# A change to a kernel

A Trainium2 kernel in Tile. Each change is traced through the code before it is run; then its result is given, and at the end why.

## The inputs

The reference program's inputs, by name, type and shape:

~~~text
x: float32 [32, 512, 512]
adj: int32 [512, 512]
L0_gnn_W: float32 [512, 256]
L0_gnn_a: float32 [2, 256, 1]
L1_gnn_Wq: float32 [512, 512]
L1_gnn_bq: float32 [512]
L1_gnn_Wk: float32 [512, 512]
L1_gnn_bk: float32 [512]
L1_gnn_Wv: float32 [512, 512]
L1_gnn_bv: float32 [512]
L1_gnn_Wo: float32 [512, 512]
L1_gnn_bo: float32 [512]
~~~

## The kernel

This version passes the check below.

~~~python
import math
from contextlib import ExitStack
import concourse.bass as bass
import concourse.tile as tile
from concourse import mybir
from concourse.masks import make_identity
from concourse._compat import with_exitstack
F32 = mybir.dt.float32
AF = mybir.ActivationFunctionType
ALU = mybir.AluOpType
P = 128
EPS = 1e-5
ALPHA = 0.2
NEG = -1000000000.0
MASKED = -1e30
MIN_INIT = 3e38
@with_exitstack
def kernel_body(
    ctx: ExitStack,
    tc: tile.TileContext,
    x: bass.AP,
    xt: bass.AP,
    adj: bass.AP,
    w: bass.AP,
    wt: bass.AP,
    a: bass.AP,
    wqt: bass.AP,
    wkt: bass.AP,
    wvt: bass.AP,
    wot: bass.AP,
    bq: bass.AP,
    bk: bass.AP,
    bv: bass.AP,
    bo: bass.AP,
    out: bass.AP,
):
    nc = tc.nc
    B, N, F = x.shape
    F1 = w.shape[1]
    H = 8
    D = F // H
    NB = N // P
    FC = F // P
    OC = F1 // P
    NP = H // 2
    SCALE = 1.0 / math.sqrt(D)
    assert math.frexp(SCALE)[0] == 0.5 and D == 64
    const = ctx.enter_context(tc.tile_pool(name="const", bufs=1))
    io = ctx.enter_context(tc.tile_pool(name="io", bufs=1))
    act = ctx.enter_context(tc.tile_pool(name="act", bufs=1))
    prob = ctx.enter_context(tc.tile_pool(name="prob", bufs=2))
    small = ctx.enter_context(tc.tile_pool(name="small", bufs=4))
    ps_s = ctx.enter_context(tc.tile_pool(name="ps_s", bufs=3, space=bass.MemoryType.PSUM))
    ps_t = ctx.enter_context(tc.tile_pool(name="ps_t", bufs=2, space=bass.MemoryType.PSUM))
    ps_m = ctx.enter_context(tc.tile_pool(name="ps_m", bufs=3, space=bass.MemoryType.PSUM))
    ident = const.tile([P, P], F32, name="ident")
    make_identity(nc, ident)
    eps = const.tile([P, 1], F32, name="eps")
    nc.gpsimd.memset(eps, EPS)
    w_sb = const.tile([P, FC, F1 + 1], F32, name="w_sb")
    wn_sb = const.tile([P, FC, P], F32, name="wn_sb")
    mask0 = const.tile([P, NB, N], F32, name="mask0")
    mask1 = const.tile([P, NB, N], F32, name="mask1")
    wq_sb = const.tile([P, FC, F], F32, name="wq_sb")
    wk_sb = const.tile([P, FC, F], F32, name="wk_sb")
    wv_sb = const.tile([P, FC, F], F32, name="wv_sb")
    wo_sb = const.tile([P, FC, F], F32, name="wo_sb")
    bq_sb = const.tile([P, FC], F32, name="bq_sb")
    bk_sb = const.tile([P, FC], F32, name="bk_sb")
    bv_sb = const.tile([P, F], F32, name="bv_sb")
    bo_sb = const.tile([P, F], F32, name="bo_sb")
    def load_x(b):
        xt_sb = io.tile([P, FC, N], F32, name=f"xt_{b}", tag="xt")
        nc.sync.dma_start(xt_sb, xt[b].rearrange("(c p) n -> p c n", p=P))
        x_sb = io.tile([P, NB, F], F32, name=f"x_{b}", tag="x")
        nc.sync.dma_start(x_sb, x[b].rearrange("(c p) f -> p c f", p=P))
        return xt_sb, x_sb
    nc.sync.dma_start(w_sb[:, :, :F1], w.rearrange("(c p) o -> p c o", p=P))
    loaded = {0: load_x(0)}
    wt_sb = prob.tile([P, OC, F], F32, name="wt_sb", tag="e", bufs=1)
    nc.scalar.dma_start(wt_sb, wt.rearrange("(c p) f -> p c f", p=P))
    a_sb = const.tile([P, OC, 2], F32, name="a_sb")
    nc.scalar.dma_start(a_sb, a)
    adj_sb = act.tile([P, NB, N], adj.dtype, name="adj_sb", tag="x1t")
    nc.scalar.dma_start(adj_sb, adj.rearrange("(c p) n -> p c n", p=P))
    for c in range(NB):
        nc.vector.tensor_scalar(
            mask0[:, c, :], adj_sb[:, c, :], -1.0, -NEG, ALU.add, ALU.mult
        )
        nc.vector.tensor_scalar(
            mask1[:, c, :], adj_sb[:, c, :], 0.0, MASKED, ALU.is_equal, ALU.mult
        )
    for dst, src in ((wq_sb, wqt), (wk_sb, wkt), (wv_sb, wvt), (wo_sb, wot)):
        nc.scalar.dma_start(dst, src.rearrange("(c p) d -> p c d", p=P))
    nc.gpsimd.dma_start(bq_sb, bq)
    nc.gpsimd.dma_start(bk_sb, bk)
    nc.gpsimd.dma_start(bv_sb, bv.partition_broadcast(P))
    nc.gpsimd.dma_start(bo_sb, bo.partition_broadcast(P))
    pa = ps_m.tile([P, FC, 2], F32, name="pa", tag="m")
    for c in range(FC):
        for o in range(OC):
            nc.tensor.matmul(
                pa[:, c, :],
                wt_sb[:, o, c * P : (c + 1) * P],
                a_sb[:, o, :],
                start=(o == 0),
                stop=(o == OC - 1),
            )
    nc.vector.tensor_copy(w_sb[:, :, F1 : F1 + 1], pa[:, :, 0:1])
    for c in range(FC):
        nc.vector.tensor_copy(wn_sb[:, c, :], pa[:, c, 1:2].to_broadcast([P, P]))
    def matmul_f(ps, lhs, rhs):
        for c in range(FC):
            nc.tensor.matmul(ps, lhs(c), rhs(c), start=(c == 0), stop=(c == FC - 1))
    def layernorm(z, name):
        stats = small.tile([P, NB, 6], F32, name=f"stats_{name}", tag="stats")
        mv = small.tile([P, NB, 2], F32, name=f"mv_{name}", tag="mv")
        for i in range(NB):
            nc.vector.bn_stats(stats[:, i, :], z[:, i, :])
            nc.vector.bn_aggr(mv[:, i, :], stats[:, i, :])
        rstd = small.tile([P, NB], F32, name=f"rstd_{name}", tag="rstd")
        nc.scalar.activation(rstd, mv[:, :, 1], AF.Sqrt, bias=eps)
        nc.vector.reciprocal(rstd, rstd)
        for i in range(NB):
            nc.vector.tensor_scalar(
                z[:, i, :],
                z[:, i, :],
                mv[:, i, 0:1],
                rstd[:, i : i + 1],
                ALU.subtract,
                ALU.mult,
            )
    def exp_rows(p, scores, mask, total, name):
        least = small.tile([P, 1], F32, name=f"least_{name}", tag="least")
        nc.vector.tensor_tensor_reduce(
            out=p,
            in0=scores,
            in1=mask,
            scale=-1.0,
            scalar=MIN_INIT,
            op0=ALU.add,
            op1=ALU.min,
            accum_out=least,
        )
        nc.scalar.activation(p, p, AF.Exp, bias=least, scale=-1.0, accum_out=total)
    def transpose_rows(dst, src, c, name, engine):
        pt = ps_t.tile([P, NB * P], F32, name=f"pt_{name}", tag="t")
        for i in range(NB):
            nc.tensor.transpose(
                pt[:, i * P : (i + 1) * P], src[:, i, c * P : (c + 1) * P], ident
            )
        if engine == "act":
            nc.scalar.copy(dst, pt)
        else:
            nc.vector.tensor_copy(dst, pt)
    st = {}
    def layer0_scores(b):
        xt_sb, x_sb = loaded[b]
        h_sb = act.tile([P, NB, F1 + 1], F32, name=f"h_{b}", tag="h")
        z = act.tile([P, NB, F], F32, name=f"x1_{b}", tag="x1")
        for i in range(NB):
            ph = ps_m.tile([P, F1 + 1], F32, name=f"ph_{b}_{i}", tag="m")
            matmul_f(
                ph, lambda c: xt_sb[:, c, i * P : (i + 1) * P], lambda c: w_sb[:, c, :]
            )
            nc.scalar.copy(h_sb[:, i, :], ph)
            nc.gpsimd.tensor_tensor(
                z[:, i, F1:], x_sb[:, i, F1:], h_sb[:, i, :F1], ALU.add
            )
        pn = ps_m.tile([P, N], F32, name=f"pn_{b}", tag="m")
        matmul_f(pn, lambda c: wn_sb[:, c, :], lambda c: xt_sb[:, c, :])
        e = prob.tile([P, NB, N], F32, name=f"e_{b}", tag="e", bufs=1)
        total = small.tile([P, NB], F32, name=f"tot0_{b}", tag="total", bufs=6)
        for i in range(NB):
            ei = e[:, i, :]
            nc.scalar.activation(ei, pn, AF.Identity, bias=h_sb[:, i, F1 : F1 + 1])
            nc.vector.scalar_tensor_tensor(ei, ei, ALPHA, ei, ALU.mult, ALU.max)
        for i in range(NB):
            exp_rows(e[:, i, :], e[:, i, :], mask0[:, i, :], total[:, i : i + 1], f"0_{b}_{i}")
        nc.vector.reciprocal(total, total)
        st["l0", b] = h_sb, z, e, total
    def layer0_values(b):
        x_sb = loaded.pop(b)[1]
        h_sb, z, e, total = st.pop(("l0", b))
        et = prob.tile([P, NB, N], F32, name=f"et_{b}", tag="pt")
        for j in range(NB):
            transpose_rows(et[:, j, :], e, j, f"e_{b}_{j}", "act" if j % 2 else "dve")
        for i in range(NB):
            po = ps_m.tile([P, F1], F32, name=f"po_{b}_{i}", tag="m")
            for j in range(NB):
                nc.tensor.matmul(
                    po,
                    et[:, j, i * P : (i + 1) * P],
                    h_sb[:, j, :F1],
                    start=(j == 0),
                    stop=(j == NB - 1),
                )
            nc.vector.scalar_tensor_tensor(
                z[:, i, :F1], po, total[:, i : i + 1], x_sb[:, i, :F1], ALU.mult, ALU.add
            )
        layernorm(z, f"0_{b}")
        if b + 1 < B:
            loaded[b + 1] = load_x(b + 1)
        res = act.tile([P, NB, F], F32, name=f"res_{b}", tag="res", bufs=2)
        for i in range(NB):
            nc.gpsimd.tensor_tensor(res[:, i, :], z[:, i, :], bo_sb, ALU.add)
        st["x1", b] = z
        st["res", b] = res
    def transpose_x1(b):
        z = st.pop(("x1", b))
        x1t = act.tile([P, FC, N], F32, name=f"x1t_{b}", tag="x1t")
        for c in range(FC):
            transpose_rows(x1t[:, c, :], z, c, f"x1_{b}_{c}", "act" if c % 2 else "dve")
        st["x1t", b] = x1t
    def project_qk(b, hp):
        x1t = st["x1t", b]
        cols = slice(hp * P, (hp + 1) * P)
        for what, w_t, bias in (("q", wq_sb, bq_sb), ("k", wk_sb, bk_sb)):
            ps = ps_m.tile([P, N], F32, name=f"p{what}_{b}_{hp}", tag="m")
            matmul_f(ps, lambda c: w_t[:, c, cols], lambda c: x1t[:, c, :])
            t = act.tile([P, N], F32, name=f"{what}_{b}_{hp}", tag=what, bufs=3)
            if what == "q":
                nc.vector.tensor_scalar(
                    t, ps, bias[:, hp : hp + 1], SCALE, ALU.add, ALU.mult
                )
            else:
                nc.scalar.activation(t, ps, AF.Identity, bias=bias[:, hp : hp + 1])
            st[what, b, hp] = t
    def project_v(b):
        x1t = st["x1t", b]
        v = act.tile([P, NB, F], F32, name=f"v_{b}", tag="v", bufs=2)
        for i in range(NB):
            ps = ps_m.tile([P, F], F32, name=f"pv_{b}_{i}", tag="m")
            matmul_f(
                ps, lambda c: x1t[:, c, i * P : (i + 1) * P], lambda c: wv_sb[:, c, :]
            )
            nc.vector.tensor_tensor(v[:, i, :], ps, bv_sb, ALU.add)
        st["v", b] = v
    def head_scores(b, hp):
        q, k = st.pop(("q", b, hp)), st.pop(("k", b, hp))
        heads = []
        for j in range(2):
            p = prob.tile([P, NB, N], F32, name=f"p_{b}_{hp}_{j}", tag="p", bufs=4)
            total = small.tile([P, NB], F32, name=f"tot_{b}_{hp}_{j}", tag="total", bufs=6)
            heads.append((p, total))
        for i in range(NB):
            for j, (p, total) in enumerate(heads):
                rows = slice(j * D, (j + 1) * D)
                ps = ps_s.tile([P, N], F32, name=f"ps_{b}_{hp}_{i}_{j}", tag="s")
                nc.tensor.matmul(
                    ps, q[rows, i * P : (i + 1) * P], k[rows, :], start=True, stop=True
                )
                exp_rows(
                    p[:, i, :], ps, mask1[:, i, :], total[:, i : i + 1], f"{b}_{hp}_{i}_{j}"
                )
        for p, total in heads:
            nc.vector.reciprocal(total, total)
            for i in range(NB):
                nc.vector.tensor_scalar(
                    p[:, i, :], p[:, i, :], total[:, i : i + 1], None, ALU.mult
                )
        st["p", b, hp] = [p for p, _ in heads]
    def head_values(b, hp):
        v = st["v", b]
        if hp == 0:
            st["ot", b] = act.tile([P, NP, N], F32, name=f"ot_{b}", tag="ot")
        pts = []
        for j, p in enumerate(st.pop(("p", b, hp))):
            pt = prob.tile([P, NB, N], F32, name=f"pt_{b}_{hp}_{j}", tag="pt")
            for c in range(NB):
                transpose_rows(
                    pt[:, c, :], p, c, f"p_{b}_{hp}_{j}_{c}", "act" if c % 2 else "dve"
                )
            pts.append(pt)
        po = ps_m.tile([P, N], F32, name=f"pav_{b}_{hp}", tag="m")
        for j, pt in enumerate(pts):
            head = 2 * hp + j
            for c in range(NB):
                nc.tensor.matmul(
                    po[j * D : (j + 1) * D, :],
                    v[:, c, head * D : (head + 1) * D],
                    pt[:, c, :],
                    start=(c == 0),
                    stop=(c == NB - 1),
                )
        nc.scalar.copy(st["ot", b][:, hp, :], po)
    def finish(b):
        ot, res = st.pop(("ot", b)), st.pop(("res", b))
        for i in range(NB):
            ps = ps_m.tile([P, F], F32, name=f"pf_{b}_{i}", tag="m")
            matmul_f(
                ps, lambda c: ot[:, c, i * P : (i + 1) * P], lambda c: wo_sb[:, c, :]
            )
            nc.vector.tensor_tensor(res[:, i, :], ps, res[:, i, :], ALU.add)
        layernorm(res, f"1_{b}")
        nc.sync.dma_start(out[b].rearrange("(c p) f -> p c f", p=P), res)
    layer0_scores(0)
    layer0_values(0)
    transpose_x1(0)
    project_v(0)
    project_qk(0, 0)
    before = None
    for b in range(B):
        more = b + 1 < B
        for hp in range(NP):
            head_scores(b, hp)
            if hp + 1 < NP:
                project_qk(b, hp + 1)
            if before is not None:
                head_values(*before)
            before = (b, hp)
            if hp == 0 and b > 0:
                finish(b - 1)
            if more:
                if hp == 0:
                    layer0_scores(b + 1)
                elif hp == 1:
                    layer0_values(b + 1)
                elif hp == 2:
                    transpose_x1(b + 1)
                else:
                    project_v(b + 1)
                    project_qk(b + 1, 0)
    head_values(*before)
    finish(B - 1)
def kernel(
    x,
    adj,
    L0_gnn_W,
    L0_gnn_a,
    L1_gnn_Wq,
    L1_gnn_bq,
    L1_gnn_Wk,
    L1_gnn_bk,
    L1_gnn_Wv,
    L1_gnn_bv,
    L1_gnn_Wo,
    L1_gnn_bo,
):
    import numpy as np
    import concourse.bacc as bacc
    from concourse.bass_utils import run_bass_kernel_spmd
    x, adj, W, a, Wq, bq, Wk, bk, Wv, bv, Wo, bo = (
        np.asarray(v)
        for v in (
            x, adj, L0_gnn_W, L0_gnn_a, L1_gnn_Wq, L1_gnn_bq, L1_gnn_Wk, L1_gnn_bk,
            L1_gnn_Wv, L1_gnn_bv, L1_gnn_Wo, L1_gnn_bo,
        )
    )
    laid_out = {
        "x": x,
        "xt": x.transpose(0, 2, 1),
        "adj": adj,
        "w": W,
        "wt": W.T,
        "a": a.reshape(2, -1, P).transpose(2, 1, 0),
        "wqt": Wq.T,
        "wkt": Wk.T,
        "wvt": Wv.T,
        "wot": Wo.T,
        "bq": bq.reshape(-1, P).T,
        "bk": bk.reshape(-1, P).T,
        "bv": bv,
        "bo": bo,
    }
    nc = bacc.Bacc("TRN2", target_bir_lowering=False, num_devices=1)
    arrays, args = {}, []
    for name, v in laid_out.items():
        v = np.ascontiguousarray(v)
        arrays[f"in_{name}_dram"] = v
        args.append(
            nc.dram_tensor(
                f"in_{name}_dram", v.shape, mybir.dt.from_np(v.dtype), kind="ExternalInput"
            ).ap()
        )
    args.append(nc.dram_tensor("out_0_dram", x.shape, F32, kind="ExternalOutput").ap())
    with tile.TileContext(nc) as tc:
        kernel_body(tc, *args)
    r = run_bass_kernel_spmd(nc, [arrays], core_ids=[0])
    return r.results[0]["out_0_dram"]
~~~

## The check

Each version is built for the chip and then run in the instruction-level simulator with its race detector on. The run must end, and the outputs must be finite and agree with the reference within bounds. A version can fail by a data race, a semaphore race, a deadlock, NaN or inf, wrong values, a read of memory that it has not written, or a refusal by the build. The simulator fills memory that was never written with NaN and refuses most reads of bytes that still belong to an earlier tile. Tile gives a tile its slot at its first write; tiles of one tag take their slots in the order in which the code first writes them, while other ready work may be reordered; a deadlock over slots is found when the kernel is built.

## Change 1, to the kernel above

~~~diff
--- before.py
+++ after.py
@@ -6,9 +6,11 @@
 from concourse.masks import make_identity
 from concourse._compat import with_exitstack
 F32 = mybir.dt.float32
+BF16 = mybir.dt.bfloat16
 AF = mybir.ActivationFunctionType
 ALU = mybir.AluOpType
 P = 128
+G = 32
 EPS = 1e-5
 ALPHA = 0.2
 NEG = -1000000000.0
@@ -35,6 +37,9 @@
     out: bass.AP,
 ):
     nc = tc.nc
+    def _prelu(out, in_, bias):
+        nc.scalar.activation(out, in_, AF.Identity, bias=bias)
+        nc.vector.scalar_tensor_tensor(out, out, ALPHA, out, ALU.mult, ALU.max)
     B, N, F = x.shape
     F1 = w.shape[1]
     H = 8
@@ -50,52 +55,74 @@
     act = ctx.enter_context(tc.tile_pool(name="act", bufs=1))
     prob = ctx.enter_context(tc.tile_pool(name="prob", bufs=2))
     small = ctx.enter_context(tc.tile_pool(name="small", bufs=4))
-    ps_s = ctx.enter_context(tc.tile_pool(name="ps_s", bufs=3, space=bass.MemoryType.PSUM))
-    ps_t = ctx.enter_context(tc.tile_pool(name="ps_t", bufs=2, space=bass.MemoryType.PSUM))
-    ps_m = ctx.enter_context(tc.tile_pool(name="ps_m", bufs=3, space=bass.MemoryType.PSUM))
+    dram = ctx.enter_context(tc.tile_pool(name="dram", bufs=2, space=bass.MemoryType.DRAM))
+    ps_s = ctx.enter_context(tc.tile_pool(name="ps_s", bufs=4, space=bass.MemoryType.PSUM))
+    ps_m = ctx.enter_context(tc.tile_pool(name="ps_m", bufs=4, space=bass.MemoryType.PSUM))
+    ctx.enter_context(tc.manual_schedule(engines={mybir.EngineType.PE}))
     ident = const.tile([P, P], F32, name="ident")
     make_identity(nc, ident)
     eps = const.tile([P, 1], F32, name="eps")
     nc.gpsimd.memset(eps, EPS)
-    w_sb = const.tile([P, FC, F1 + 1], F32, name="w_sb")
-    wn_sb = const.tile([P, FC, P], F32, name="wn_sb")
-    mask0 = const.tile([P, NB, N], F32, name="mask0")
-    mask1 = const.tile([P, NB, N], F32, name="mask1")
+    w_sb = const.tile([P, FC, 2 + F1], F32, name="w_sb")
+    mask0 = const.tile([P, NB, N], BF16, name="mask0")
+    mask0t = const.tile([P, NB, N], BF16, name="mask0t")
+    mask1 = const.tile([P, NB, N], BF16, name="mask1")
     wq_sb = const.tile([P, FC, F], F32, name="wq_sb")
     wk_sb = const.tile([P, FC, F], F32, name="wk_sb")
     wv_sb = const.tile([P, FC, F], F32, name="wv_sb")
     wo_sb = const.tile([P, FC, F], F32, name="wo_sb")
     bq_sb = const.tile([P, FC], F32, name="bq_sb")
+    bqs_sb = const.tile([P, FC], F32, name="bqs_sb")
     bk_sb = const.tile([P, FC], F32, name="bk_sb")
-    bv_sb = const.tile([P, F], F32, name="bv_sb")
+    bv_sb = const.tile([P, FC], F32, name="bv_sb")
     bo_sb = const.tile([P, F], F32, name="bo_sb")
-    def load_x(b):
+    st = {}
+    def load_xt(b):
         xt_sb = io.tile([P, FC, N], F32, name=f"xt_{b}", tag="xt")
         nc.sync.dma_start(xt_sb, xt[b].rearrange("(c p) n -> p c n", p=P))
-        x_sb = io.tile([P, NB, F], F32, name=f"x_{b}", tag="x")
+        st["xt", b] = xt_sb
+    def load_x(b):
+        x_sb = io.tile([P, NB, F], F32, name=f"x_{b}", tag="x", bufs=3)
         nc.sync.dma_start(x_sb, x[b].rearrange("(c p) f -> p c f", p=P))
-        return xt_sb, x_sb
-    nc.sync.dma_start(w_sb[:, :, :F1], w.rearrange("(c p) o -> p c o", p=P))
-    loaded = {0: load_x(0)}
-    wt_sb = prob.tile([P, OC, F], F32, name="wt_sb", tag="e", bufs=1)
+        st["x1", b] = x_sb
+    nc.sync.dma_start(w_sb[:, :, 2:], w.rearrange("(c p) o -> p c o", p=P))
+    load_xt(0)
+    load_x(0)
+    wt_sb = prob.tile([P, OC, F], F32, name="wt_sb", tag="pt", bufs=1)
     nc.scalar.dma_start(wt_sb, wt.rearrange("(c p) f -> p c f", p=P))
     a_sb = const.tile([P, OC, 2], F32, name="a_sb")
     nc.scalar.dma_start(a_sb, a)
-    adj_sb = act.tile([P, NB, N], adj.dtype, name="adj_sb", tag="x1t")
+    adj_sb = prob.tile([P, NB, N], adj.dtype, name="adj_sb", tag="t", bufs=2)
     nc.scalar.dma_start(adj_sb, adj.rearrange("(c p) n -> p c n", p=P))
+    adjp_sb = prob.tile([P, NB, N], adj.dtype, name="adjp_sb", tag="t", bufs=2)
+    for g in range(4):
+        nc.scalar.dma_start(
+            adjp_sb[g * G : (g + 1) * G],
+            adj[g * P : (g + 1) * P].rearrange("(i q) n -> q i n", q=G),
+        )
+    maskf = prob.tile([P, NB, N], F32, name="maskf", tag="et", bufs=1)
     for c in range(NB):
         nc.vector.tensor_scalar(
-            mask0[:, c, :], adj_sb[:, c, :], -1.0, -NEG, ALU.add, ALU.mult
-        )
+            maskf[:, c, :], adj_sb[:, c, :], -1.0, -NEG, ALU.add, ALU.mult
+        )
+        nc.vector.tensor_copy(mask0[:, c, :], maskf[:, c, :])
+    for c in range(NB):
         nc.vector.tensor_scalar(
-            mask1[:, c, :], adj_sb[:, c, :], 0.0, MASKED, ALU.is_equal, ALU.mult
-        )
-    for dst, src in ((wq_sb, wqt), (wk_sb, wkt), (wv_sb, wvt), (wo_sb, wot)):
+            mask1[:, c, :].rearrange("p (g i q) -> p i g q", g=4, i=NB),
+            adjp_sb[:, c, :].rearrange("p (i g q) -> p i g q", g=4, i=NB),
+            0.0,
+            MASKED,
+            ALU.is_equal,
+            ALU.mult,
+        )
+    for dst, src in ((wv_sb, wvt), (wq_sb, wqt), (wk_sb, wkt), (wo_sb, wot)):
         nc.scalar.dma_start(dst, src.rearrange("(c p) d -> p c d", p=P))
     nc.gpsimd.dma_start(bq_sb, bq)
     nc.gpsimd.dma_start(bk_sb, bk)
-    nc.gpsimd.dma_start(bv_sb, bv.partition_broadcast(P))
+    with nc.allow_non_contiguous_dma(reason="512 numbers, once"):
+        nc.gpsimd.dma_start(bv_sb, bv.rearrange("(c p) -> p c", p=P))
     nc.gpsimd.dma_start(bo_sb, bo.partition_broadcast(P))
+    nc.vector.tensor_scalar(bqs_sb, bq_sb, SCALE, None, ALU.mult)
     pa = ps_m.tile([P, FC, 2], F32, name="pa", tag="m")
     for c in range(FC):
         for o in range(OC):
@@ -106,12 +133,19 @@
                 start=(o == 0),
                 stop=(o == OC - 1),
             )
-    nc.vector.tensor_copy(w_sb[:, :, F1 : F1 + 1], pa[:, :, 0:1])
-    for c in range(FC):
-        nc.vector.tensor_copy(wn_sb[:, c, :], pa[:, c, 1:2].to_broadcast([P, P]))
+    nc.vector.tensor_copy(w_sb[:, :, :2], pa)
+    for j in range(NB):
+        pm = ps_m.tile([P, N], F32, name=f"pm_{j}", tag="m")
+        for i in range(NB):
+            nc.tensor.transpose(
+                pm[:, i * P : (i + 1) * P], maskf[:, i, j * P : (j + 1) * P], ident
+            )
+        nc.scalar.copy(mask0t[:, j, :], pm)
     def matmul_f(ps, lhs, rhs):
         for c in range(FC):
             nc.tensor.matmul(ps, lhs(c), rhs(c), start=(c == 0), stop=(c == FC - 1))
+    def psum(name):
+        return ps_m.tile([P, N], F32, name=name, tag="m")
     def layernorm(z, name):
         stats = small.tile([P, NB, 6], F32, name=f"stats_{name}", tag="stats")
         mv = small.tile([P, NB, 2], F32, name=f"mv_{name}", tag="mv")
@@ -130,10 +164,9 @@
                 ALU.subtract,
                 ALU.mult,
             )
-    def exp_rows(p, scores, mask, total, name):
-        least = small.tile([P, 1], F32, name=f"least_{name}", tag="least")
+    def minus_max(out, scores, mask, least):
         nc.vector.tensor_tensor_reduce(
-            out=p,
+            out=out,
             in0=scores,
             in1=mask,
             scale=-1.0,
@@ -142,187 +175,259 @@
             op1=ALU.min,
             accum_out=least,
         )
-        nc.scalar.activation(p, p, AF.Exp, bias=least, scale=-1.0, accum_out=total)
-    def transpose_rows(dst, src, c, name, engine):
-        pt = ps_t.tile([P, NB * P], F32, name=f"pt_{name}", tag="t")
-        for i in range(NB):
-            nc.tensor.transpose(
-                pt[:, i * P : (i + 1) * P], src[:, i, c * P : (c + 1) * P], ident
-            )
-        if engine == "act":
-            nc.scalar.copy(dst, pt)
-        else:
-            nc.vector.tensor_copy(dst, pt)
-    st = {}
-    def layer0_scores(b):
-        xt_sb, x_sb = loaded[b]
-        h_sb = act.tile([P, NB, F1 + 1], F32, name=f"h_{b}", tag="h")
-        z = act.tile([P, NB, F], F32, name=f"x1_{b}", tag="x1")
-        for i in range(NB):
-            ph = ps_m.tile([P, F1 + 1], F32, name=f"ph_{b}_{i}", tag="m")
-            matmul_f(
-                ph, lambda c: xt_sb[:, c, i * P : (i + 1) * P], lambda c: w_sb[:, c, :]
-            )
-            nc.scalar.copy(h_sb[:, i, :], ph)
-            nc.gpsimd.tensor_tensor(
-                z[:, i, F1:], x_sb[:, i, F1:], h_sb[:, i, :F1], ALU.add
-            )
-        pn = ps_m.tile([P, N], F32, name=f"pn_{b}", tag="m")
-        matmul_f(pn, lambda c: wn_sb[:, c, :], lambda c: xt_sb[:, c, :])
-        e = prob.tile([P, NB, N], F32, name=f"e_{b}", tag="e", bufs=1)
-        total = small.tile([P, NB], F32, name=f"tot0_{b}", tag="total", bufs=6)
-        for i in range(NB):
-            ei = e[:, i, :]
-            nc.scalar.activation(ei, pn, AF.Identity, bias=h_sb[:, i, F1 : F1 + 1])
-            nc.vector.scalar_tensor_tensor(ei, ei, ALPHA, ei, ALU.mult, ALU.max)
-        for i in range(NB):
-            exp_rows(e[:, i, :], e[:, i, :], mask0[:, i, :], total[:, i : i + 1], f"0_{b}_{i}")
-        nc.vector.reciprocal(total, total)
-        st["l0", b] = h_sb, z, e, total
-    def layer0_values(b):
-        x_sb = loaded.pop(b)[1]
-        h_sb, z, e, total = st.pop(("l0", b))
-        et = prob.tile([P, NB, N], F32, name=f"et_{b}", tag="pt")
+    def transpose_blocks(t, i, src):
+        nc.vector.transpose(
+            t[:, :, :, i, :].rearrange("p r c q -> p c r q"),
+            src.rearrange("p (c r k) -> p c r k", r=4, k=G),
+        )
+    def move_one(dst, t):
+        for g in range(4):
+            for r in range(4):
+                nc.sync.dma_start(
+                    dst[r * G : (r + 1) * G, g], t[g * G : (g + 1) * G, r]
+                )
+    def move_pair(dst, t):
+        for g in range(4):
+            for r in range(4):
+                nc.sync.dma_start(
+                    dst[r * G : (r + 1) * G, g], t[g * G : (g + 1) * G, r]
+                )
+    def l0_project(b, i):
+        if i == 0:
+            h_sb = act.tile([P, NB, F1 + 3], F32, name=f"h_{b}", tag="h")
+            nc.gpsimd.memset(h_sb[:, :, F1 + 2 :], 1.0)
+            st["h", b] = h_sb
+        xt_sb, h_sb, z = st["xt", b], st["h", b], st["x1", b]
+        ph = ps_m.tile([P, 2 + F1], F32, name=f"ph_{b}_{i}", tag="m")
+        matmul_f(ph, lambda c: xt_sb[:, c, i * P : (i + 1) * P], lambda c: w_sb[:, c, :])
+        nc.scalar.copy(h_sb[:, i, : F1 + 2], ph)
+        nc.gpsimd.tensor_tensor(
+            z[:, i, F1:], z[:, i, F1:], h_sb[:, i, 2 : F1 + 2], ALU.add
+        )
+    def l0_maxima(b):
+        h_sb = st["h", b]
+        d = dram.tile([P, NB, 2], F32, name=f"d_att_{b}", tag="datt")
+        nc.sync.dma_start(d, h_sb[:, :, :2])
+        rows = io.tile([P, 3, N], F32, name=f"rows_{b}", tag="xt")
+        row = rows[:, :2].rearrange("p a (n i k) -> p (a n) i k", i=NB, k=2)
+        nc.gpsimd.dma_start(row, d.partition_broadcast(P))
+        least = small.tile([P, NB], F32, name=f"least0_{b}", tag="least0", bufs=2)
+        for i in range(NB):
+            e = prob.tile([P, N], F32, name=f"e_{b}_{i}", tag="p", bufs=6)
+            _prelu(e.rearrange('p (i n) -> p i n', i=NB), row[:, :, :, 1].rearrange('p n i -> p i n'), h_sb[:, i, 0:1])
+            minus_max(e, e, mask0[:, i, :], least[:, i : i + 1])
+        dl = dram.tile([P, NB], F32, name=f"d_least_{b}", tag="dleast")
+        nc.sync.dma_start(dl, least)
+        et = prob.tile([P, NB, N], F32, name=f"et_{b}", tag="et", bufs=1)
         for j in range(NB):
-            transpose_rows(et[:, j, :], e, j, f"e_{b}_{j}", "act" if j % 2 else "dve")
-        for i in range(NB):
-            po = ps_m.tile([P, F1], F32, name=f"po_{b}_{i}", tag="m")
-            for j in range(NB):
-                nc.tensor.matmul(
-                    po,
-                    et[:, j, i * P : (i + 1) * P],
-                    h_sb[:, j, :F1],
-                    start=(j == 0),
-                    stop=(j == NB - 1),
-                )
-            nc.vector.scalar_tensor_tensor(
-                z[:, i, :F1], po, total[:, i : i + 1], x_sb[:, i, :F1], ALU.mult, ALU.add
-            )
+            _prelu(et[:, j, :].rearrange('p (i n) -> p i n', i=NB), row[:, :, :, 0].rearrange('p n i -> p i n'), h_sb[:, j, 1:2])
+            nc.gpsimd.tensor_tensor(et[:, j, :], et[:, j, :], mask0t[:, j, :], ALU.add)
+        st["l0", b] = et, dl, rows
+    def l0_weights(b):
+        et, dl, rows = st["l0", b]
+        row = rows[:, 2].rearrange("p (n i) -> p n i", i=NB)
+        nc.gpsimd.dma_start(row, dl.partition_broadcast(P))
+        for j in range(NB):
+            e = et[:, j, :].rearrange("p (i n) -> p i n", i=NB)
+            nc.vector.tensor_tensor(e, e, row.rearrange("p n i -> p i n"), ALU.add)
+            nc.scalar.activation(et[:, j, :], et[:, j, :], AF.Exp)
+    def l0_values(b, i):
+        h_sb, z = st["h", b], st["x1", b]
+        et = st["l0", b][0]
+        po = ps_m.tile([P, F1 + 1], F32, name=f"po_{b}_{i}", tag="m")
+        for j in range(NB):
+            nc.tensor.matmul(
+                po,
+                et[:, j, i * P : (i + 1) * P],
+                h_sb[:, j, 2:],
+                start=(j == 0),
+                stop=(j == NB - 1),
+            )
+        inv = small.tile([P, 1], F32, name=f"inv0_{b}_{i}", tag="inv0", bufs=2)
+        nc.vector.reciprocal(inv, po[:, F1:])
+        nc.vector.scalar_tensor_tensor(
+            z[:, i, :F1], po[:, :F1], inv, z[:, i, :F1], ALU.mult, ALU.add
+        )
+    def l0_end(b):
+        z = st["x1", b]
         layernorm(z, f"0_{b}")
-        if b + 1 < B:
-            loaded[b + 1] = load_x(b + 1)
-        res = act.tile([P, NB, F], F32, name=f"res_{b}", tag="res", bufs=2)
-        for i in range(NB):
-            nc.gpsimd.tensor_tensor(res[:, i, :], z[:, i, :], bo_sb, ALU.add)
-        st["x1", b] = z
-        st["res", b] = res
-    def transpose_x1(b):
-        z = st.pop(("x1", b))
-        x1t = act.tile([P, FC, N], F32, name=f"x1t_{b}", tag="x1t")
-        for c in range(FC):
-            transpose_rows(x1t[:, c, :], z, c, f"x1_{b}_{c}", "act" if c % 2 else "dve")
+        t = prob.tile([P, 4, FC, NB, G], F32, name=f"x1t_b_{b}", tag="et", bufs=1)
+        for i in range(NB):
+            transpose_blocks(t, i, z[:, i, :])
+        x1t = act.tile([P, 4, FC, NB, G], F32, name=f"x1t_{b}", tag="x1t", bufs=2)
+        move_one(x1t, t)
         st["x1t", b] = x1t
-    def project_qk(b, hp):
+        for i in range(NB):
+            nc.gpsimd.tensor_tensor(z[:, i, :], z[:, i, :], bo_sb, ALU.add)
+    def project(b, hp, what):
         x1t = st["x1t", b]
         cols = slice(hp * P, (hp + 1) * P)
-        for what, w_t, bias in (("q", wq_sb, bq_sb), ("k", wk_sb, bk_sb)):
-            ps = ps_m.tile([P, N], F32, name=f"p{what}_{b}_{hp}", tag="m")
-            matmul_f(ps, lambda c: w_t[:, c, cols], lambda c: x1t[:, c, :])
-            t = act.tile([P, N], F32, name=f"{what}_{b}_{hp}", tag=what, bufs=3)
-            if what == "q":
-                nc.vector.tensor_scalar(
-                    t, ps, bias[:, hp : hp + 1], SCALE, ALU.add, ALU.mult
+        w_t = wq_sb if what == "q" else wk_sb
+        ps = psum(f"p{what}_{b}_{hp}")
+        matmul_f(
+            ps,
+            lambda c: w_t[:, c, cols],
+            lambda c: x1t[:, :, c].rearrange("p g i q -> p g (i q)"),
+        )
+        t = act.tile([P, N], F32, name=f"{what}_{b}_{hp}", tag=what, bufs=2)
+        if what == "q":
+            nc.scalar.activation(
+                t, ps, AF.Identity, bias=bqs_sb[:, hp : hp + 1], scale=SCALE
+            )
+        else:
+            nc.scalar.activation(t, ps, AF.Identity, bias=bk_sb[:, hp : hp + 1])
+        st[what, b, hp] = t
+    def project_v(b, i):
+        x1t = st["x1t", b]
+        v = act.tile([P, F], F32, name=f"v_{b}_{i}", tag="v", bufs=6)
+        ps = psum(f"pv_{b}_{i}")
+        matmul_f(
+            ps,
+            lambda c: x1t[:, i, c].rearrange("p i q -> p (i q)"),
+            lambda c: wv_sb[:, c, :],
+        )
+        nc.scalar.copy(v, ps)
+        st["v", b, i] = v
+    def head_scores(b, hp, i):
+        q, k = st["q", b, hp], st["k", b, hp]
+        if i == 0:
+            st["t", b, hp] = prob.tile(
+                [P, 4, 2, FC, NB, G], F32, name=f"t_{b}_{hp}", tag="t", bufs=2
+            )
+            st["tot", b, hp] = small.tile(
+                [P, 2, NB], F32, name=f"tot_{b}_{hp}", tag="total", bufs=3
+            )
+        t, total = st["t", b, hp], st["tot", b, hp]
+        pss = []
+        for j in range(2):
+            rows = slice(j * D, (j + 1) * D)
+            ps = ps_s.tile([P, N], F32, name=f"ps_{b}_{hp}_{i}_{j}", tag="s")
+            nc.tensor.matmul(
+                ps, q[rows, i * P : (i + 1) * P], k[rows, :], start=True, stop=True
+            )
+            pss.append(ps)
+        pp = []
+        for j in range(2):
+            name = f"{b}_{hp}_{i}_{j}"
+            p = prob.tile([P, N], F32, name=f"p_{name}", tag="p", bufs=6)
+            least = small.tile([P, 1], F32, name=f"least_{name}", tag="least", bufs=6)
+            minus_max(p, pss[j], mask1[:, i, :], least)
+            nc.scalar.activation(
+                p, p, AF.Exp, bias=least, scale=-1.0, accum_out=total[:, j, i : i + 1]
+            )
+            pp.append(p)
+        for j in range(2):
+            transpose_blocks(t[:, :, j], i, pp[j])
+        if i == NB - 1:
+            nc.vector.reciprocal(total, total)
+            d = dram.tile([2, P, NB], F32, name=f"d_tot_{b}_{hp}", tag="dtot")
+            nc.sync.dma_start(d.rearrange("j p i -> p j i"), total)
+            inv = act.tile([P, P, NB], F32, name=f"inv_{b}_{hp}", tag="row", bufs=2)
+            for j in range(2):
+                nc.gpsimd.dma_start(
+                    inv[j * D : (j + 1) * D], d[j].partition_broadcast(D)
                 )
-            else:
-                nc.scalar.activation(t, ps, AF.Identity, bias=bias[:, hp : hp + 1])
-            st[what, b, hp] = t
-    def project_v(b):
-        x1t = st["x1t", b]
-        v = act.tile([P, NB, F], F32, name=f"v_{b}", tag="v", bufs=2)
-        for i in range(NB):
-            ps = ps_m.tile([P, F], F32, name=f"pv_{b}_{i}", tag="m")
-            matmul_f(
-                ps, lambda c: x1t[:, c, i * P : (i + 1) * P], lambda c: wv_sb[:, c, :]
-            )
-            nc.vector.tensor_tensor(v[:, i, :], ps, bv_sb, ALU.add)
-        st["v", b] = v
-    def head_scores(b, hp):
-        q, k = st.pop(("q", b, hp)), st.pop(("k", b, hp))
-        heads = []
-        for j in range(2):
-            p = prob.tile([P, NB, N], F32, name=f"p_{b}_{hp}_{j}", tag="p", bufs=4)
-            total = small.tile([P, NB], F32, name=f"tot_{b}_{hp}_{j}", tag="total", bufs=6)
-            heads.append((p, total))
-        for i in range(NB):
-            for j, (p, total) in enumerate(heads):
-                rows = slice(j * D, (j + 1) * D)
-                ps = ps_s.tile([P, N], F32, name=f"ps_{b}_{hp}_{i}_{j}", tag="s")
-                nc.tensor.matmul(
-                    ps, q[rows, i * P : (i + 1) * P], k[rows, :], start=True, stop=True
-                )
-                exp_rows(
-                    p[:, i, :], ps, mask1[:, i, :], total[:, i : i + 1], f"{b}_{hp}_{i}_{j}"
-                )
-        for p, total in heads:
-            nc.vector.reciprocal(total, total)
-            for i in range(NB):
-                nc.vector.tensor_scalar(
-                    p[:, i, :], p[:, i, :], total[:, i : i + 1], None, ALU.mult
-                )
-        st["p", b, hp] = [p for p, _ in heads]
+            st["inv", b, hp] = inv
+            pt = prob.tile([P, 4, 2, FC, NB, G], F32, name=f"pt_{b}_{hp}", tag="pt", bufs=1)
+            move_pair(pt, st.pop(("t", b, hp)))
+            st["pt", b, hp] = pt
     def head_values(b, hp):
-        v = st["v", b]
-        if hp == 0:
-            st["ot", b] = act.tile([P, NP, N], F32, name=f"ot_{b}", tag="ot")
-        pts = []
-        for j, p in enumerate(st.pop(("p", b, hp))):
-            pt = prob.tile([P, NB, N], F32, name=f"pt_{b}_{hp}_{j}", tag="pt")
-            for c in range(NB):
-                transpose_rows(
-                    pt[:, c, :], p, c, f"p_{b}_{hp}_{j}_{c}", "act" if c % 2 else "dve"
-                )
-            pts.append(pt)
-        po = ps_m.tile([P, N], F32, name=f"pav_{b}_{hp}", tag="m")
-        for j, pt in enumerate(pts):
-            head = 2 * hp + j
-            for c in range(NB):
+        pt, inv = st.pop(("pt", b, hp)), st.pop(("inv", b, hp))
+        po = psum(f"pav_{b}_{hp}")
+        for c in range(NB):
+            for j in range(2):
+                head = 2 * hp + j
                 nc.tensor.matmul(
                     po[j * D : (j + 1) * D, :],
-                    v[:, c, head * D : (head + 1) * D],
-                    pt[:, c, :],
+                    st["v", b, c][:, head * D : (head + 1) * D],
+                    pt[:, :, j, c, :, :].rearrange("p g i q -> p g (i q)"),
                     start=(c == 0),
                     stop=(c == NB - 1),
                 )
-        nc.scalar.copy(st["ot", b][:, hp, :], po)
-    def finish(b):
-        ot, res = st.pop(("ot", b)), st.pop(("res", b))
-        for i in range(NB):
-            ps = ps_m.tile([P, F], F32, name=f"pf_{b}_{i}", tag="m")
-            matmul_f(
-                ps, lambda c: ot[:, c, i * P : (i + 1) * P], lambda c: wo_sb[:, c, :]
-            )
-            nc.vector.tensor_tensor(res[:, i, :], ps, res[:, i, :], ALU.add)
-        layernorm(res, f"1_{b}")
-        nc.sync.dma_start(out[b].rearrange("(c p) f -> p c f", p=P), res)
-    layer0_scores(0)
-    layer0_values(0)
-    transpose_x1(0)
-    project_v(0)
-    project_qk(0, 0)
+        ot = act.tile([P, N], F32, name=f"ot_{b}_{hp}", tag="ot", bufs=5)
+        nc.vector.tensor_tensor(
+            ot.rearrange("p (g i q) -> p g i q", g=4, i=NB),
+            po.rearrange("p (g i q) -> p g i q", g=4, i=NB),
+            inv.rearrange("p (g q) i -> p g i q", g=4),
+            ALU.mult,
+        )
+        st["ot", b, hp] = ot
+    def finish(b, i):
+        z = st["x1", b]
+        ps = psum(f"pf_{b}_{i}")
+        matmul_f(
+            ps, lambda c: st["ot", b, c][:, i * P : (i + 1) * P], lambda c: wo_sb[:, c, :]
+        )
+        nc.vector.tensor_tensor(z[:, i, :], ps, z[:, i, :], ALU.add)
+        if i == NB - 1:
+            layernorm(z, f"1_{b}")
+            nc.sync.dma_start(out[b].rearrange("(c p) f -> p c f", p=P), z)
+    def qk(b, hp):
+        project(b, hp, "q")
+        project(b, hp, "k")
+    for i in range(NB):
+        l0_project(0, i)
+    load_x(1)
+    l0_maxima(0)
+    pb = psum("pb")
+    matmul_f(pb, lambda c: bv_sb[:, c : c + 1].to_broadcast([P, P]), lambda c: wo_sb[:, c, :])
+    nc.vector.tensor_tensor(bo_sb, pb, bo_sb, ALU.add)
+    l0_weights(0)
+    load_xt(1)
+    for i in range(NB):
+        l0_values(0, i)
+    l0_end(0)
+    qk(0, 0)
+    project_v(0, 0)
+    project_v(0, 1)
     before = None
     for b in range(B):
         more = b + 1 < B
         for hp in range(NP):
-            head_scores(b, hp)
-            if hp + 1 < NP:
-                project_qk(b, hp + 1)
+            head_scores(b, hp, 0)
+            head_scores(b, hp, 1)
+            if hp == 0 and more:
+                for i in range(NB):
+                    l0_project(b + 1, i)
+                l0_maxima(b + 1)
+            elif hp == 1:
+                project_v(b, 3)
+                if b + 2 < B:
+                    load_xt(b + 2)
+                if more:
+                    for i in range(NB):
+                        l0_values(b + 1, i)
+            elif hp == 2 and b > 0:
+                for i in range(1, NB):
+                    finish(b - 1, i)
+            elif hp == 3 and more:
+                qk(b + 1, 0)
+            head_scores(b, hp, 2)
+            head_scores(b, hp, 3)
             if before is not None:
                 head_values(*before)
             before = (b, hp)
-            if hp == 0 and b > 0:
-                finish(b - 1)
-            if more:
-                if hp == 0:
-                    layer0_scores(b + 1)
-                elif hp == 1:
-                    layer0_values(b + 1)
-                elif hp == 2:
-                    transpose_x1(b + 1)
-                else:
-                    project_v(b + 1)
-                    project_qk(b + 1, 0)
+            if hp == 0:
+                qk(b, 1)
+                if more:
+                    l0_weights(b + 1)
+                project_v(b, 2)
+            elif hp == 1:
+                if more:
+                    l0_end(b + 1)
+                qk(b, 2)
+                if b > 0:
+                    finish(b - 1, 0)
+            elif hp == 2:
+                qk(b, 3)
+                if b + 2 < B:
+                    load_x(b + 2)
+            elif more:
+                project_v(b + 1, 0)
+                project_v(b + 1, 1)
     head_values(*before)
-    finish(B - 1)
+    for i in range(NB):
+        finish(B - 1, i)
 def kernel(
     x,
     adj,
~~~

### Trace

1. Hunks in order.
- Constants: adds `BF16` and `G = 32`; adds `_prelu`, an ACT Identity followed by a DVE max.
- Pools: `ps_t` goes, `ps_s` and `ps_m` take 4 banks each, a DRAM pool appears, PE gets `manual_schedule`.
- Constant tiles: bf16 masks, `w_sb` with 2+F1 columns, `bqs_sb`, and `bv_sb` as [P,FC].
- Loads: split into `load_xt` (tag xt, 1 slot) and `load_x` (tag x, 3). Setup tiles move to tags pt, t and et. `adjp_sb` is a row-permuted adj.
- Layer 0: transposed weights are built directly, with maxima passed through DRAM. A ones column gives the sum.
- Layer 1: 32x32 DVE transposes plus partition-moving DMAs. The reciprocals go through DRAM to `inv`. `bv` is folded into `bo_sb`.
- The main loop is interleaved anew.

2. Space. The code implies F=2*F1; NP=4 heads pairs with D=64 give F=512, F1=256. The four-way reshapes give N=512.
- const: 512+32+4128+12288+32768+128+2048+32 = 51936.
- io: 8192+24576 = 32768.
- act: h 4160, x1t 16384, q and k 8192, v 12288, row 4096, ot 10240 = 55360.
- prob: pt 16384, t 32768, et 8192, p 12288 = 69632.
- small: 384+128+128+64+64+96+192 = 1056.
- The sum is 210752 bytes against about 208 KiB; about 2,100 remain. PSUM is 4+4 = 8 banks. Both fit.

3. Does the DVE transpose plus move give x1 transposed? Block (g; c,r) yields `t[g*32+k, r, c, i, q]` = x1[token i*128+g*32+q, feature c*128+r*32+k]. This matches the Trainium skill's VectorE page: only 32x32 blocks are transposed. `dst[r*G:(r+1)*G, g] <- t[g*G:(g+1)*G, r]` puts feature r*32+k on its partition. All 16 (g,r) pairs run, so every byte of `x1t` is written. Columns of q and k are at g*128+i*32+q for token i*128+g*32+q.

4. Does `mask1` follow that permutation? Query block i, partition a*32+q is token a*128+i*32+q. `adjp_sb[g*G...]` from `"(i q) n -> q i n"` holds row g*128+i*32+q at partition g*32+q, block i: equal. The columns are written through `(g i q) -> i g q` from `(i g q)`: equal as well.

5. Values. After the pair move, `pt[r*32+k, g, j, c, i, q]` has key position c*128+r*32+k. `project_v(b,c)` uses `x1t[:, c, chunk]`, whose output partition m is position c*128+m: the same key. Its output column g*128+i*32+q is a query at partition g*32+q of block i, hence token g*128+i*32+q, natural order. `inv` as `"p (g q) i -> p g i q"` picks total[g*32+q, i], the right divisor. `finish` therefore reads natural rows.

6. The folded bias: the weights sum to 1 after `inv`, so bv@Wo is a constant row. `pb` sums bv[k]*wot[k,f] over four chunks and is added to `bo_sb` before `l0_end(0)` reads it. The zero-step stationary operand stays on dim 0 partitions with a free step of 0; the skill names no rule against it.

7. Layer 0. `pa` gives columns 0 (a0) and 1 (a1). `d` is [p,i,k]; `row` merges a (512) and n (64 steps of 8) into 128, then i, k. Maxima use neighbour `row[...,1]` with bias `h[...,0:1]`. The transposed side uses `row[...,0]` with bias `h[...,1:2]`. Both produce the same fp32 sum, and `mask0`/`mask0t` round the same maskf to bf16. `least` is -max, and `rows[:,2]` is read as (n i), matching dl. `h_sb[:, :, F1+2:]` is memset to 1, so `po[:, F1:]` is the sum. Is any byte of h unwritten? Columns 0..257 come from the copy and 258 from the memset: none.

8. PSUM in `head_values`: j=0 and j=1 groups interleave in one bank, both with start at c=0. j=0 writes partitions 0-63, j=1 writes 64-127. By the Trainium skill's PSUM page a first matmul clears bits only in the quadrants it writes, so neither clears the other. Head scores use two row tiles but two separate banks. Each output spans at most 512 fp32.

9. Slot deadlock on tag pt, bufs=1? `head_scores(b,hp,3)` writes the new pt before `head_values(*before)` reads the old one in code order. The old readers need v, the old pt and a bank, never the new pt. PE in code order runs scores (0,1), then values (0,0); the move of pt(0,1) waits for those and blocks no PE instruction before them. t(0,2) needs t(0,0) freed, whose move needed only wt_sb freed. t(0,3) needs t(0,1), whose move waits on values (0,0), issued at the end of hp=1. At b=1, hp=0 the new move waits on values (0,3), issued the same trip. No cycle.

10. Other tags.
- v, 6 slots: v(0,0..3), v(1,0), v(1,1), then v(1,2) reuses v(0,0), last read by values (0,3), issued just before it. v(b,3) is made in hp=1 before values (b,0).
- ot, 5 slots: ot(1,0) is the fifth. ot(1,1) comes after `finish(0,1..3)` at hp=2.
- x, 3 slots: `load_x(3)` at b=1, hp=2 follows finish(0,3).
- xt, 1 slot: xt_0, rows_0, xt_1 after `l0_weights(0)`, rows_1, xt_2 at hp=1. Each follows its predecessor's readers.
- et: maskf, et_0, x1t_b_0, et_1, x1t_b_1, each after the last reader.
- q and k, 2 slots: q(b+1,0) joins q(b,3) only.
- x1t, 2 slots: x1t_2 needs x1t_0, unused by then.
- The last trip, b=B-1, skips every `more` branch and still makes v(b,2) and v(b,3).

11. Operand legality. GpSimd touches only SBUF. `tensor_tensor` with `po` has one PSUM input. Some DVE outputs carry three free dims. DMAs step partitions only in dim 0, and the broadcast sources are DRAM. The [P,4,128] moving operand against a [P,512] output has equal counts; whether the builder compares shapes is not printed. `bv` strided is inside `allow_non_contiguous_dma`. DRAM bounces use pool tiles, so writer and reader are tracked; `manual_schedule` fixes PE order, and its internals are unseen.

12. Weighing. Nothing found fails. The riskiest access is the single-slot `pt` rewritten ahead of its old reader in code order; it is closed by `head_values(*before)`, issued in the same trip and independent of the new pt. The remaining doubts are the builder's view of multi-dimensional transpose and matmul operands, and the narrow SBUF margin. The forecast is a pass.

Verdict before the run: it passes the check (chance of passing: 79 in 100).

### Result

The version passed the check.

## Why change 1 passed

A near version deadlocked:

~~~text
DeadlockException: Deadlock detected!
Tile h_1_390 (needed by I-391, InstMemset from kernel.py::198) is waiting for a slot of tag 'h' of pool 'act' (bufs=1); all of that tag's slots are held by h_0_172.
Tile x_3_1481 (needed by I-1482, InstDMACopy from kernel.py::86) is waiting for a slot of tag 'x' of pool 'io' (bufs=3); all of that tag's slots are held by x_0_103, x_1_204, x_2_833.
Tile rows_0_208 (needed by I-209, InstDMACopy from kernel.py::213) is waiting for a slot of tag 'xt' of pool 'io' (bufs=1); all of that tag's slots are held by xt_1_202.
If the tiles on a line above must be live at the same time, raise bufs= for their tag or give some of them another tag.
[cut]
~~~

From that version to this one:

~~~diff
--- before.py
+++ after.py
@@ -368,5 +368,4 @@
     for i in range(NB):
         l0_project(0, i)
-    load_xt(1)
     load_x(1)
     l0_maxima(0)
@@ -375,4 +374,5 @@
     nc.vector.tensor_tensor(bo_sb, pb, bo_sb, ALU.add)
     l0_weights(0)
+    load_xt(1)
     for i in range(NB):
         l0_values(0, i)
~~~

The rule comes from the task's statement of Tile and from the message: tiles of one tag are first written in code order, and tag `xt` has one slot shared by `xt_sb` and `rows`. Here the order is `xt_0`, `rows_0`, `xt_1`. `rows_0` replaces `xt_0` after the `l0_project(0, i)` calls, its last readers. `load_xt(1)` stands after `l0_weights(0)`, the last reader of `rows_0`, so the slot is free without waiting on later work.

The near version put `load_xt(1)` before `l0_maxima(0)`. `xt_1` then held the slot, and the message says that `rows_0_208` waits on `xt_1_202`. The readers of `xt_1` are the `l0_project(1, i)` calls, which also write `h_1`. Tag `h` has one slot, held by `h_0`, which `l0_maxima(0)` and `l0_values(0, i)` still read. The `l0_project(1, i)` matmuls that read `xt_1` need no `h` slot, but `manual_schedule` keeps them on PE behind the `l0_values(0, i)` matmuls, which need `et_0`, made from `rows_0`, and the circle closes: `rows_0`, `xt_1`, `l0_project(1, i)`, `l0_values(0, i)`, `rows_0`. The message prints the `h` and `xt` waits; the reader chain comes from the code. The `x_3_1481` line is likely a consequence, since `x_0` stays live until `finish(0, 3)`.

The old load's place differed, but `rows` did not exist in the kernel before change 1, so there only the `xt_sb` tiles of successive batches shared that slot. On a chip: not run.

The trace in hindsight. The forecast was right. Step 10 decided it: "xt_0, rows_0, xt_1 after `l0_weights(0)`" is the order on which the near version broke. Step 10 left out tag `h`, whose one slot the message also names; in this version `l0_values(0, i)` frees it before `h_1` is written. Step 12 named `pt` as the riskiest access, while the near run points to `xt`. The pass settles for build and simulator the doubts of steps 11 and 12 on operand shapes and space. It settles nothing about the chip. Step 11 rested on unseen internals of `manual_schedule`.

To carry over. When a change lets a new tile share a one-slot tag with a prefetched one, list the first writes in code order and check that each earlier tile's last reader needs neither the later tile nor a slot that its users hold, and that `manual_schedule` does not keep it behind work that needs the later tile.
